# Moving the two activation-input loads (x for the first layernorm and x for the residual) from the SP queue to the ACT queue

A Trainium2 kernel in raw Bass, reviewed for correctness before it was run.

## The reference

~~~python
import numpy as np
import jax
import jax.numpy as jnp
def _softmax(x, axis=-1):
    return jax.nn.softmax(x, axis=axis)
def _gelu(x):
    return jax.nn.gelu(x, approximate=True)
def _silu(x):
    return jax.nn.silu(x)
def _sigmoid(x):
    return jax.nn.sigmoid(x)
def _layernorm(x, axis=-1, eps=1e-05):
    m = jnp.mean(x, axis=axis, keepdims=True)
    v = jnp.var(x, axis=axis, keepdims=True)
    return (x - m) / jnp.sqrt(v + eps)
def _scatter_add(tgt, idx, src, axis=0):
    return tgt.at[idx].add(src)
def _segment_sum(src, seg, n):
    return jax.ops.segment_sum(src, seg, n)
kernel_name = 'mk_adaln_d1_jaxref_r4_6c6e47'
def setup_inputs(seed: int=0):
    np.random.seed(seed)
    _w = jnp.asarray
    def _L0_attn_setup():
        import jax, jax.numpy as jnp
        import numpy as np
        D_MODEL = 256
        N_HEADS = 16
        HEAD_DIM = D_MODEL // N_HEADS
        NEG_INF = jnp.float32(-1e+30)
        def _alibi_causal_mask(S, dtype):
            q = jnp.arange(S)[:, None]
            k = jnp.arange(S)[None, :]
            return jnp.where(k <= q, -(q - k).astype(dtype), NEG_INF)
        key = jax.random.key(seed)
        ks = jax.random.split(key, 5)
        B, S, D = (4, 512, D_MODEL)
        scale = 1.0 / np.sqrt(D)
        x = jax.random.normal(ks[0], (B, S, D), dtype=jnp.float32)
        w_qkv = jax.random.normal(ks[1], (3 * D, D), dtype=jnp.float32) * scale
        b_qkv = jnp.zeros((3 * D,), dtype=jnp.float32)
        w_out = jax.random.normal(ks[2], (D, D), dtype=jnp.float32) * scale
        b_out = jnp.zeros((D,), dtype=jnp.float32)
        return {'x': x, 'w_qkv': w_qkv, 'b_qkv': b_qkv, 'w_out': w_out, 'b_out': b_out}
    _L0_attn_in = _L0_attn_setup()
    def _L0_ffn_setup():
        import jax, jax.numpy as jnp
        import numpy as np
        TOP_P = 0.3
        key = jax.random.key(seed)
        k1, k2, k3, k4 = jax.random.split(key, 4)
        B, S, D, H, E = (4, 1024, 256, 256, 8)
        x = jax.random.normal(k1, (B, S, D), dtype=jnp.float32)
        gate_W = jax.random.normal(k2, (E, D), dtype=jnp.float32) / np.float32(np.sqrt(D))
        expert_W = jax.random.normal(k3, (E, H, D), dtype=jnp.float32) / np.float32(np.sqrt(D))
        out_W = jax.random.normal(k4, (D, H), dtype=jnp.float32) / np.float32(np.sqrt(H))
        return {'x': x, 'gate_W': gate_W, 'expert_W': expert_W, 'out_W': out_W}
    _L0_ffn_in = _L0_ffn_setup()
    _L0_c = _w((lambda *s: np.random.randn(*s).astype(np.float32) * 0.05)(32, 256))
    _L0_wmod = _w((lambda *s: np.random.randn(*s).astype(np.float32) * 0.05)(256, 6 * 256) * 256 ** (-0.5))
    _d = {'L0_attn_x': _L0_attn_in['x'], 'L0_attn_w_qkv': _L0_attn_in['w_qkv'], 'L0_attn_b_qkv': _L0_attn_in['b_qkv'], 'L0_attn_w_out': _L0_attn_in['w_out'], 'L0_attn_b_out': _L0_attn_in['b_out'], 'L0_ffn_gate_W': _L0_ffn_in['gate_W'], 'L0_ffn_expert_W': _L0_ffn_in['expert_W'], 'L0_ffn_out_W': _L0_ffn_in['out_W'], 'L0_c': _L0_c, 'L0_wmod': _L0_wmod}
    _x0 = _d['L0_attn_x']
    _d['L0_attn_x'] = jax.random.normal(jax.random.fold_in(jax.random.key(seed), 1), (32, 512, 256), dtype=_x0.dtype)
    del _x0
    return _d
def reference(L0_attn_x, L0_attn_w_qkv, L0_attn_b_qkv, L0_attn_w_out, L0_attn_b_out, L0_ffn_gate_W, L0_ffn_expert_W, L0_ffn_out_W, L0_c, L0_wmod):
    def _L0_attn_ref(x, w_qkv, b_qkv, w_out, b_out):
        import jax, jax.numpy as jnp
        import numpy as np
        D_MODEL = 256
        N_HEADS = 16
        HEAD_DIM = D_MODEL // N_HEADS
        NEG_INF = jnp.float32(-1e+30)
        def _alibi_causal_mask(S, dtype):
            q = jnp.arange(S)[:, None]
            k = jnp.arange(S)[None, :]
            return jnp.where(k <= q, -(q - k).astype(dtype), NEG_INF)
        B, S, D = x.shape
        H, hd = (N_HEADS, HEAD_DIM)
        qkv = x @ w_qkv.T + b_qkv
        q, k, v = jnp.split(qkv, 3, axis=-1)
        q = q.reshape(B, S, H, hd).transpose(0, 2, 1, 3)
        k = k.reshape(B, S, H, hd).transpose(0, 2, 1, 3)
        v = v.reshape(B, S, H, hd).transpose(0, 2, 1, 3)
        scores = jnp.einsum('bhqd,bhkd->bhqk', q, k) / np.sqrt(hd)
        scores = scores + _alibi_causal_mask(S, scores.dtype)
        probs = jax.nn.softmax(scores, axis=-1)
        out = jnp.einsum('bhqk,bhkd->bhqd', probs, v)
        out = out.transpose(0, 2, 1, 3).reshape(B, S, D)
        return out @ w_out.T + b_out
    def _L0_ffn_ref(x, gate_W, expert_W, out_W):
        import jax, jax.numpy as jnp
        import numpy as np
        TOP_P = 0.3
        B, S, D = x.shape
        E = gate_W.shape[0]
        N = B * S
        p = jax.nn.softmax(jnp.einsum('bsd,ed->bse', x, gate_W), axis=-1).reshape(N, E)
        tpi = (p > TOP_P).astype(jnp.int32)
        cnt = jnp.sum(tpi[:, :, None] == jnp.arange(E)[None, None, :], axis=1)
        scale = cnt.astype(x.dtype) * p
        x2 = x.reshape(N, D)
        h = jnp.einsum('nd,ehd->neh', x2, expert_W)
        final = jnp.einsum('neh,ne->nh', h, scale)
        out = jnp.einsum('nh,dh->nd', final, out_W).reshape(B, S, D)
        return out
    x = L0_attn_x
    mod = (_silu(L0_c) @ L0_wmod).reshape(L0_c.shape[0], 6, 1, -1)
    sa, ca, ga, sb, cb, gb = (mod[:, 0], mod[:, 1], mod[:, 2], mod[:, 3], mod[:, 4], mod[:, 5])
    ga = (2 * (ga >= 0) - 1) * jnp.maximum(jnp.abs(ga), 0.25)
    gb = (2 * (gb >= 0) - 1) * jnp.maximum(jnp.abs(gb), 0.25)
    h = _layernorm(x, axis=-1) * (1 + ca) + sa
    x = x + ga * _L0_attn_ref(h, L0_attn_w_qkv, L0_attn_b_qkv, L0_attn_w_out, L0_attn_b_out)
    h = _layernorm(x, axis=-1) * (1 + cb) + sb
    x = x + gb * _L0_ffn_ref(h, L0_ffn_gate_W, L0_ffn_expert_W, L0_ffn_out_W)
    return x
_drawn_inputs = setup_inputs
def setup_inputs(seed=0):
    import zlib
    import numpy as np
    out = dict(_drawn_inputs(seed))
    spreads = {'L0_attn_b_qkv': (0.0, 0.294), 'L0_attn_b_out': (0.0, 0.32)}
    factors = {}
    for name, (base, spread) in spreads.items():
        noise = np.random.default_rng([zlib.crc32(name.encode()), seed]).standard_normal(out[name].shape)
        drawn = base * np.exp(spread * noise) if base else spread * noise
        out[name] = jnp.asarray(drawn.astype(out[name].dtype))
    for name, factor in factors.items():
        out[name] = (out[name] * factor).astype(out[name].dtype)
    return out
~~~

## The kernel before

This version passed the check below.

Parts that the change does not touch are left out, as marked.

~~~python
from contextlib import ExitStack
import numpy as np
import concourse.bass as bass
from concourse import mybir
F32 = mybir.dt.float32
F16 = mybir.dt.float16
BF16 = mybir.dt.bfloat16
ALU = mybir.AluOpType
ACT = mybir.ActivationFunctionType
AX = mybir.AxisListType
P = 128
WS = 16.0
FS = 4 * WS * WS
QONE = 64.0
EPS = 1e-5
TOP_P = 0.3
SLOTS = 16
PE_AT = {
    0: [(0, "out", 0, -2), (3, "ta", 0, 1)],
    1: [(0, "out", 1, -2), (3, "mt", 1, 0)],
    2: [(0, "ta", 1, 1), (2, "pv", 3, -1)],
    3: [],
    4: [(0, "qk", 0, 1), (0, "qk", 1, 1), (1, "t2", 0, -2)],
    5: [(1, "t2", 1, -2), (1, "v", 0, 1)],
    6: [(0, "mt", 2, 0), (2, "gate", 0, -2)],
    7: [(0, "pv", 0, 0), (3, "qk", 2, 1), (3, "moe", 0, -2)],
    8: [(3, "mt", 3, 0)],
    9: [(0, "qk", 3, 1), (3, "moe", 1, -2)],
    10: [],
    11: [(0, "pv", 1, 0), (3, "moe", 2, -2)],
    12: [],
    13: [(0, "moe", 3, -2)],
    14: [(0, "v", 1, 1), (0, "mt", 0, 1)],
    15: [(0, "pv", 2, 0)],
}
BANK = {("ta", 0): 1, ("ta", 1): 0, ("mt", 1): 1, ("qk", 0): 1, ("qk", 1): 0, ("t2", 0): 1, ("t2", 1): 0,
        ("mt", 2): 0, ("v", 0): 1, ("gate", 0): 0, ("qk", 2): 0, ("moe", 0): 1, ("mt", 3): 0, ("qk", 3): 1,
        ("moe", 1): 0, ("moe", 2): 0, ("moe", 3): 1, ("mt", 0): 1, ("v", 1): 0, ("out", 0): 0, ("out", 1): 0,
        ("pv", 0): 1, ("pv", 1): 1, ("pv", 2): 0, ("pv", 3): 1}
ACT_AT = {
    0: [(2, "hf_a", 0, 1)],
    1: [(0, "hh_a", 0, 1), (2, "negm", 1, 0), (2, "hf_a", 1, 1)],
    2: [(1, "hh_a", 1, 1), (2, "ou", 3, -1)],
    4: [(0, "qk_hi", 0, 1), (0, "qk_hi", 1, 1), (1, "hf_c", 0, -2), (1, "hh_c", 0, -2), (2, "hf_c", 1, -2),
        (3, "hh_c", 1, -2)],
    5: [(2, "negm", 2, 0)],
    6: [(0, "vst", 0, 1), (1, "gate_exp", 0, -2)],
    7: [(0, "ou", 0, 0), (1, "qk_hi", 2, 1), (2, "z0", 0, -2)],
    8: [(3, "negm", 3, 0)],
    9: [(0, "qk_hi", 3, 1), (3, "oh", 0, -1), (3, "z0", 1, -2)],
    10: [(1, "oh", 1, -1)],
    11: [(2, "ou", 1, 0)],
    12: [(2, "z0", 2, -2)],
    13: [(0, "z0", 3, -2)],
    14: [(0, "vst", 1, 1), (2, "negm", 0, 1), (3, "ou", 2, 0)],
}
DVE_AT = {
    0: [(0, "rmax", 1, 0), (0, "ot", 0, -2), (3, "bn_c", 0, -2), (3, "ot", 1, -2)],
    1: [(3, "bn_c", 1, -2)],
    2: [(1, "bn_c", 2, -2), (1, "bn_c", 3, -2), (2, "ag_c", 0, -2)],
    4: [(0, "qk_lo", 0, 1), (1, "qk_lo", 1, 1), (1, "invert", 0, -1)],
    5: [(0, "rmax", 2, 0)],
    6: [(1, "gate_max", 0, -2), (3, "gate_rest", 0, -2)],
    7: [(3, "bn_a", 0, 2), (3, "bn_a", 1, 2), (3, "rmax", 3, 0)],
    8: [(0, "qk_lo", 2, 1), (0, "zs", 0, -2)],
    10: [(0, "qk_lo", 3, 1), (1, "bn_a", 2, 2), (2, "zs", 1, -2), (2, "bn_a", 3, 2)],
    11: [(0, "ag_a", 0, 2)],
    12: [(3, "zs", 2, -2)],
    13: [(1, "zs", 3, -2), (1, "rmax", 0, 1)],
}
POOL_AT = {
    0: [(0, "hl_a", 0, 2), (0, "hl_a", 1, 2), (0, "norm_c", 0, -1), (0, "xg", 0, 0), (0, "hl_c", 0, -1),
        (0, "spread", 3, 1), (0, "hl_c", 1, -1), (0, "om", 0, 0), (0, "om", 1, 0), (0, "ol", 0, 0), (0, "ol", 1, 0),
        (0, "finish", 0, -1), (0, "norm_a", 0, 3)],
    1: [(0, "finish", 1, -1), (0, "x1", 0, 0), (0, "x1", 1, 0), (0, "spread", 0, 2), (0, "spread", 1, 2)],
    6: [(0, "spread", 2, 2)],
}
SP_AT = {
    0: [(0, "store_qk", 0, 2), (0, "store_qk", 1, 2), (0, "store_rz", 0, 0), (0, "load_stack", 0, 2),
        (0, "load_aug", 2, 1), (0, "load_rz", 0, 0), (0, "load_aug", 3, 1), (0, "load_stack", 1, 2),
        (0, "store_ou", 0, 1), (0, "store_qk", 3, 2), (0, "store_qk", 2, 2), (0, "load_c", 0, 1)],
    1: [(0, "load_stack", 2, 2), (0, "load_a", 0, 4), (0, "load_aug", 0, 2), (0, "store_ou", 1, 1), (0, "store_res", 0, -1),
        (0, "store_ou", 2, 1), (0, "load_gb", 0, 0), (0, "load_stack", 3, 2), (0, "load_ga", 0, 1),
        (0, "load_aug", 1, 2), (0, "store_ou", 3, 1)],
    2: [(0, "load_z", 0, 1), (0, "load_o", 0, 1)],
}
PE_END = {**PE_AT, 11: [(0, "pv", 1, 0)], 12: [(3, "out", 0, -1)], 13: [(3, "out", 1, -1)], 14: [], 15: [(3, "pv", 2, 0)]}
ACT_END = {**ACT_AT, 12: [], 13: [], 14: [], 15: [(3, "ou", 2, 0)]}
DVE_END = {**DVE_AT, 12: [(3, "ot", 0, -1)], 13: [(3, "ot", 1, -1)],
           14: [(3, "bn_c", 0, -1), (3, "bn_c", 1, -1), (3, "bn_c", 2, -1), (3, "bn_c", 3, -1), (3, "ag_c", 0, -1)]}
POOL_END = {**POOL_AT, 1: [(0, "x1", 0, 0), (0, "x1", 1, 0)]}
SP_END = {0: SP_AT[0], 1: [(0, "store_ou", 1, 1), (0, "store_ou", 2, 1)]}
C_LOADS, Q_LOADS, W_LOADS, X_LOADS = 2, 3, 6, 4
SILU, SILU_T, MOD_A, WQKV, FIRST, MOD_B, WO_P, WEIGHTS, EXPERTS, GAIN, ROWS = 3, 5, 7, 13, 15, 17, 19, 27, 31, 39, 41
LATE = {("gate", 0): GAIN, ("moe", 2): ROWS}
PE_SILU_T, PE_MOD_A, PE_QKV, PE_MOD_B, PE_TURNED, PE_LATE = 1, 2, 2, 6, 7, 7
HALF = 64
PARTS = 48
MX_ROWS = 49
ST_ROWS = 50
STACK_DMAS = 4
NEG = -1e30
def build(nc, x, w_qkv, b_qkv, w_out, b_out, gate_w, expert_w, out_w, cond, wmod,
          ident_d, mask_d, kaug_d, qaug_d, sel_d, out):
    NB, S, D = x.shape
    H, HD = 16, 16
    QT = S // P
    DC = D // P
    E = gate_w.shape[0]
    HP = H // 2
    assert (S, D, QT, DC) == (512, 256, 4, 2) and E == 8
    ctx = ExitStack()
    with ctx:
        def sb(name, shape, dt):
            return ctx.enter_context(nc.sbuf_tensor(name, shape, dt))
        def sem(name):
            return ctx.enter_context(nc.semaphore(name))
        def dram(name, shape, dt):
            return nc.dram_tensor(name, shape, dt, kind="Internal").ap()
        ps = ctx.enter_context(nc.psum_tensor("ps", [P, 8, 512], F32))
        ST, MX, MISC = 0, 3, 6
# ... lines 122 to 153 left out
        qk_st = sb("qk_st", [P, 2, 2, S], F16)
        ou = sb("ou", [P, 4, S], F32)
        oc = sb("oc", [P, DC, S], F32)
        zc = sb("zc", [64, P], F32)
        zr = sb("zr", [64, P], F32)
        rz = sb("rz", [P, DC, S], F32)
        om = sb("om", [P, DC, S], F32)
        oh = sb("oh", [P, DC, S], F16)
        ol = sb("ol", [P, DC, S], F16)
        xc = sb("xc", [P, QT, D], F32)
        xg = sb("xg", [P, QT, D], F32)
        ga_bc = sb("ga_bc", [P, 2, D], F32)
# ... lines 166 to 191 left out
        scl = sb("scl", [P, 2, QT], F32)
        z0 = sb("z0", [P, QT, D], F32)
        zs = sb("zs", [P, QT, D], F32)
        zg = sb("zg", [P, QT, D], F32)
# ... lines 196 to 238 left out
        for name in ("ld_c", "ld_m", "ld_q", "ld_w", "ld_x", "set_dve", "set_pe", "set_act", "set_ready", "rows_stored", "kaug_loaded",
                     "xa_loaded", "lna_stats", "lna_aggr", "lna_ready", "rsa_ready", "xna_ready",
                     "ta_ready", "hfa_ready", "hha_ready", "hla_ready", "qk_ready", "qk_hi", "qk_lo",
                     "qk_stored0", "qk_stored1", "qk_stored2", "qk_stored3", "stack_loaded0", "stack_loaded1",
# ... lines 243 to 245 left out
                     "zc_loaded", "oc_loaded", "zr_ready", "rz_stored", "rz_loaded", "om_ready", "oh_ready",
                     "ol_ready", "out_ready", "ot_ready", "x1_ready", "xc_loaded", "ga_loaded", "xg_ready",
                     "lnc_stats", "lnc_aggr", "lnc_ready", "rsc_ready", "xnc_ready", "gb_loaded",
                     "t2_ready", "hfc_ready", "hhc_ready", "hlc_ready", "gate_ready", "gate_step", "gate_exp",
                     "scl_ready", "sel_loaded", "zb_ready", "zg_last", "res_last", "last_rows", "moe_ready", "z0_ready", "zs_ready", "zg_ready", "res_ready", "res_stored"):
            sm(name)
# ... lines 252 to 254 left out
        READ = {"ta": ("hha_ready", 2), "qk": ("qk_lo", 4), "mt": ("nm_ready", 4), "t2": ("hhc_ready", 2),
                "gate": ("gate_step", 8), "moe": ("zs_ready", 4), "v": ("v_evicted", 2), "out": ("ot_ready", 2),
                "pv": ("ou_ready", 4)}
        LAST = NB - 1
        PRE = NB - 2
        TAIL = {("out", 0, PRE): (3, "mx_read", NB * 48), ("out", 1, PRE): (4, "mx_read", NB * 48),
# ... lines 261 to 268 left out
                ("moe", 2, LAST): (7, "hlc_ready", NB * 2), ("moe", 3, LAST): (2, "zs_ready", PRE * 4 + 1)}
        def x_of(b):
            return xb if b % 2 else xa
        def bank_of(name, n, b):
# ... lines 273 to 275 left out
        def iterations(eng, one, drain=None, end=0):
            for i in range(-2, NB + end if drain else NB + 2):
                one(i)
            if drain:
                drain()
        early = ("load_a", "bn_a", "ag_a", "norm_a")
        def play(i, t, table, steps, part=None, late={}):
            for place in range(4):
                for at, name, n, off in table.get(t, []):
                    if at == place and live(i + off) and not (name in early and i + off == 0):
                        steps[name](i + off, n)
                    elif at == place and i + off == -2 and (name, n) in late:
                        late[name, n]()
                if part is not None and place < 3:
                    part(i, t, place)
        SIDE = [(t, name, n, off) for t in range(SLOTS) for at, name, n, off in sorted(PE_AT.get(t, []), key=lambda x: x[0])]
# ... lines 292 to 304 left out
        CHUNK = [[(0, 0, 1), (1, 1, 1), (2, 2, 1), (3, 3, 1)], [(0, 1, 3), (2, 3, 1)], [(1, 2, 2)]]
        PCOL = {0: 4 * P, 1: 8 * P, 2: 7 * P}
        BLOCKS = [4, 4, 2]
        MX_AT = [(0, 5), (11, 1), (7, 1)]
        MOVES = [6, 2, 2]
        ROWS_AT = [[(0, 0, 1, 0), (1, 1, 1, 1), (2, 2, 1, 2), (3, 3, 1, 3)], [(3, 0, 3, 1), (2, 1, 1, 0)],
                   [(1, 0, 1, 0), (2, 0, 1, 1)]]
        def mask_key(u):
            return mk[:, u * P:(u + 1) * P]
        EYE = mk[:, 4 * P:4 * P + 4 * HALF]
        @block.sync
        def _(sp):
            def ld(name, dst, src, **kw):
                sp.dma_start(dst, src, **kw).then_inc(s[name], 16)
            ld("ld_c", c_nat, cond)
            ld("ld_c", ident[:], ident_d)
            sp.dma_start(xa[:], x[0].rearrange("(t p) d -> p t d", p=P)).then_inc(s["xa_loaded"], 16)
            wm = wmod.rearrange("(k p) n -> p k n", p=P)
            ld("ld_m", wm_nat[:, :, 0:2 * D], wm[:, :, 0:2 * D])
            ld("ld_q", wq_nat, w_qkv.rearrange("(k p) d -> p k d", p=P))
            ld("ld_q", b_raw, b_qkv[0:2 * D].rearrange("(c p) -> p c", p=P), allow_slow_non_contiguous=True)
            ld("ld_q", m_nat, mask_d)
            ld("ld_w", wm_nat[:, :, 3 * D:5 * D], wm[:, :, 3 * D:5 * D])
            ld("ld_w", wo_nat, w_out.rearrange("(k p) d -> p k d", p=P))
            ld("ld_w", ow_nat, out_w.rearrange("(k p) d -> p k d", p=P))
            ld("ld_w", g_nat, gate_w)
            for e in range(2):
                ld("ld_w", ex_nat[:, e], expert_w[e].rearrange("(k p) d -> p k d", p=P))
            for j in range(2):
                at = HALF * j + PARTS
                sp.dma_start(kz[at:at + 2, :, :], kaug_d).then_inc(s["kaug_loaded"], 16)
                sp.dma_start(qs[at:at + 1, :, :], qaug_d).then_inc(s["kaug_loaded"], 16)
            for n, part in enumerate((2, 5)):
                ld("ld_x", wg_nat[:, :, n, :], wm[:, :, part * D:(part + 1) * D])
            ld("ld_x", bo_bc, b_out.rearrange("(o d) -> o d", o=1).broadcast_to([NB, D]))
            ld("ld_x", bv[:], b_qkv[2 * D:3 * D].rearrange("(a c r) -> r a c", c=DC, r=HD), allow_slow_non_contiguous=True)
            sp.wait_ge(s["kaug_loaded"], 64)
            def load_a(b, _):
                wait(sp, "xna_ready", (b - 1) * QT)
                sp.dma_start(x_of(b)[:], x[b].rearrange("(t p) d -> p t d", p=P)).then_inc(s["xa_loaded"], 16)
            def store_qk(b, n):
                wait(sp, "qk_lo", b * 4 + n + 1)
                for g in (n // 2 * 2, n // 2 * 2 + 1):
                    wait(sp, f"stack_loaded{g}", b * STACK_DMAS * 16)
                both = 1 - n % 2
                sp.dma_start(qk_d[n % 2, n // 2, :, both:both + 2, :], qk_st[:, n % 2]).then_inc(
                    s[f"qk_stored{n}"], 16)
                sp.dma_start(qk_d[n % 2, n // 2, :, 2 * (n % 2), :], qk_st[:, n % 2, 0]).then_inc(s[f"qk_stored{n}"], 16)
            def load_stack(b, g):
                c, at = g // 2, 64 * (g % 2)
                wait(sp, f"qk_stored{2 * c}", (b + 1) * 32)
                wait(sp, f"qk_stored{2 * c + 1}", (b + 1) * 32)
                wait(sp, "st_ready", b * 48 - 48 + 12 * (g + 1))
                done = s[f"stack_loaded{g}"]
                pr = slice(2 * g, 2 * g + 2)
                src = qk_d[:, c, at:at + 64].rearrange("k (a j r) l t -> k a j (r l) t", a=2, j=2)
                for j in range(2):
                    rows = slice(HALF * j, HALF * j + PARTS)
                    sp.dma_start(qs[rows, pr, :], src[0, :, j].rearrange("a r t -> r a t")).then_inc(done, 16)
                    sp.dma_start(kz[rows, pr, :], src[1, :, j].rearrange("a r t -> r a t")).then_inc(done, 16)
                if (b, g) == (0, 0):
                    load_a(1, 0)
            def load_aug(b, g):
                wait(sp, "nm_ready", b * 4 + g + 1)
                sp.dma_start(qs[MX_ROWS::HALF, 2 * g:2 * g + 2, :].rearrange("j a (t q) -> j (a t) q", t=QT),
                             negm[:]).then_inc(s["aug_loaded"], 16)
            def last_rows():
                wait(sp, "va_ready", NB * 4)
                src = rows_d[LAST:NB, 0:2 * D].rearrange("o (k d) -> o k d", k=2).broadcast_to([P, 2, D])
                sp.dma_start(ga_last, src).then_inc(s["last_rows"], 16)
                sp.dma_start(gb_last, rows_d[LAST:NB, 2 * D:3 * D].broadcast_to([P, D])).then_inc(s["last_rows"], 16)
            def last_sums(g):
                wait(sp, "om_ready", LAST * 2)
                if g == 0:
                    sp.dma_start(sel, sel_d).then_inc(s["sel_loaded"], 16)
                wait(sp, "ou_ready", LAST * 4 + g + 1)
                wait(sp, "zr_ready", LAST)
                sp.dma_start(zc[HD * g:HD * (g + 1), :], ou[HD::32, g, :].rearrange("j (u t) -> j u t", u=QT)).then_inc(
                    s["zc_loaded"], 16)
                for j in range(4 if g < 3 else 2):
                    sp.dma_start(oc[2 * g + j // 2::8, j % 2, :], ou[32 * j:32 * j + HD, g, :]).then_inc(
                        s["oc_loaded"], 16)
            def store_ou(b, g):
                if b == LAST:
                    if g == 0:
                        last_rows()
                    last_sums(g)
                    return
                wait(sp, "ou_ready", b * 4 + g + 1)
                wait(sp, "oc_loaded", b * 16)
                wait(sp, "zc_loaded", b * 16)
                sp.dma_start(ou_d[P * g:P * (g + 1), :], ou[:, g, :]).then_inc(s["ou_stored"], 16)
            def load_z(b, _):
                if b == LAST:
                    return
                wait(sp, "ou_stored", (b + 1) * 64)
                wait(sp, "zr_ready", b)
                sp.dma_start(zc[:], ou_d.rearrange("(h r) (u t) -> h r u t", r=32, u=4)[:, 16]).then_inc(
                    s["zc_loaded"], 16)
            def load_o(b, _):
                if b == LAST:
                    return
                wait(sp, "ou_stored", (b + 1) * 64)
                wait(sp, "om_ready", b * 2)
                src = ou_d.rearrange("(h r) t -> r h t", r=32)[0:HD]
                sp.dma_start(oc[:].rearrange("p c t -> p (c t)"), src).then_inc(s["oc_loaded"], 16)
            def store_rz(b, _):
                if b == LAST:
                    return
                wait(sp, "zr_ready", b + 1)
                wait(sp, "rz_loaded", b * 16)
                sp.dma_start(rz_d.rearrange("h (u t) -> (h u) t", u=4), zr[:]).then_inc(s["rz_stored"], 16)
            def load_rz(b, _):
                if b == LAST:
                    return
                wait(sp, "rz_stored", (b + 1) * 16)
                wait(sp, "om_ready", b * 2)
                src = rz_d.rearrange("(o h) t -> o h t", o=1).broadcast_to([HD, H, S])
                sp.dma_start(rz[:].rearrange("p c t -> p (c t)"), src).then_inc(s["rz_loaded"], 16)
            def load_c(b, _):
                wait(sp, "xg_ready", b)
                sp.dma_start(xc[:], x[b].rearrange("(t p) d -> p t d", p=P)).then_inc(s["xc_loaded"], 16)
            def load_ga(b, _):
                if b == 0:
                    wait(sp, "set_dve", ROWS)
                    sp.dma_start(rows_d, mrow).then_inc(s["rows_stored"], 16)
                wait(sp, "ot_ready", b * 2)
                wait(sp, "rows_stored", 16)
                src = rows_d[b:b + 1, 0:2 * D].rearrange("o (k d) -> o k d", k=2).broadcast_to([P, 2, D])
                sp.dma_start(ga_bc[:], src).then_inc(s["ga_loaded"], 16)
            def load_gb(b, _):
                wait(sp, "zg_ready", b * 2)
                wait(sp, "rows_stored", 16)
                sp.dma_start(gb_bc[:], rows_d[b:b + 1, 2 * D:3 * D].broadcast_to([P, D])).then_inc(
                    s["gb_loaded"], 16)
            def store_res(b, _):
                wait(sp, "res_ready", (b + 1) * 2)
                sp.dma_start(out[b].rearrange("(t p) d -> p t d", p=P), res[:]).then_inc(s["res_stored"], 16)
            def drain():
                last_sums(3)
                store_res(PRE - 1, 0)
                load_gb(PRE, 0)
                store_res(PRE, 0)
                wait(sp, "res_ready", LAST * 2 + 1)
                sp.dma_start(out[LAST, 0:2 * P].rearrange("(t p) d -> p t d", p=P), res_l[:, 0:2, :]).then_inc(
                    s["res_stored"], 16)
                wait(sp, "res_last", 1)
                sp.dma_start(out[LAST, 2 * P:].rearrange("(t p) d -> p t d", p=P), res_l[:, 2:4, :]).then_inc(
                    s["res_stored"], 16)
            steps = dict(load_stack=load_stack, store_ou=store_ou, load_gb=load_gb, load_aug=load_aug, load_c=load_c,
                         store_qk=store_qk, load_a=load_a, load_z=load_z, load_o=load_o, load_ga=load_ga, store_rz=store_rz,
                         load_rz=load_rz, store_res=store_res)
            def one(i):
                for t in range(SLOTS):
                    play(i, t, SP_END if i == PRE else SP_AT, steps)
            iterations(sp, one, drain, -1)
            wait(sp, "res_stored", (NB + 1) * 16)
        @block.tensor
        def _(pe):
            mm = nc.tensor.matmul
            def turn(n, src, rows=P):
                return nc.tensor.transpose(ps[:, n // 4, (n % 4) * P:(n % 4) * P + rows], src, ident[0:rows, 0:rows])
            pe.wait_ge(s["ld_c"], C_LOADS * 16)
            pe.wait_ge(s["set_dve"], SILU)
            for c in range(DC):
                x_ = turn(22 + c, c_silu[:, c * P:(c + 1) * P], NB)
            x_.then_inc(s["set_pe"], 1)
            def modulation(bank, first, parts):
                for n, part in enumerate(parts):
                    for c in range(DC):
                        for k in range(DC):
                            col = part * D + c * P
                            x_ = mm(ps[:, bank, (2 * n + c) * NB:(2 * n + c + 1) * NB], wm_nat[:, k, col:col + P],
                                    c_silu_t[:, k, :], start=(k == 0), stop=(k == DC - 1))
                x_.then_inc(s["set_pe"], 1)
            pe.wait_ge(s["ld_m"], 16)
            pe.wait_ge(s["set_dve"], SILU_T)
            modulation(5, 0, (1, 0))
            pe.wait_ge(s["ld_q"], Q_LOADS * 16)
            for n in range(12):
                x_ = turn(n, wq_nat[:, n % 6, n // 6 * P:(n // 6 + 1) * P])
                if n % 4 == 3:
                    x_.then_inc(s["set_pe"], 1)
            def modulation_b():
# ... lines 489 to 551 left out
            def ta(b, n):
                dst = to("ta", n, b)
                wait(pe, "xna_ready", (b + 1) * QT)
                for t in range(QT):
                    x_ = nc.tensor.transpose(dst[:, t * P:(t + 1) * P], xn_a[:, t, n * P:(n + 1) * P], ident[:])
# ... lines 557 to 592 left out
            def out_(b, n):
                dst = to("out", n, b)
                wait(pe, "ol_ready", (b + 1) * 2)
                for u in range(2):
                    t = slice((2 * n + u) * P, (2 * n + u + 1) * P)
                    pairs = []
                    for c in range(DC):
                        pairs += [(oh[:, c, t], wo_hi[:, c, :]), (oh[:, c, t], wo_lo[:, c, :]),
                                  (ol[:, c, t], wo_hi[:, c, :])]
                    x_ = products(dst[:, u * D:(u + 1) * D], pairs)
# ... lines 603 to 688 left out
            def qk_first(b, n):
# ... lines 690 to 692 left out
                if (b, n) == (0, 1):
                    turn_weights()
            steps = dict(ta=ta, t2=t2, qk=qk_first, v=v_, mt=mt, out=out_, gate=gate, moe=moe, pv=weigh)
            def drain():
                weigh(LAST, 3)
# ... lines 698 to 712 left out
            def one(i):
                for t in range(SLOTS):
                    if (i, t) == (-1, 8):
# ... lines 716 to 718 left out
                        pe.wait_ge(s["kaug_loaded"], 64)
                    play(i, t, PE_END if i == LAST else PE_AT, steps, both, late)
            iterations(pe, one, drain)
        @block.scalar
        def _(act):
# ... lines 724 to 759 left out
                nc.scalar.activation(qk_st[:, k, 0, :], ps[:, MISC + BANK["qk", n], :], ACT.Identity,
                                     bias=bqk[:, 2 * k + n // 2:2 * k + n // 2 + 1]).then_inc(s["qk_hi"], 1)
            def vst_(b, n):
                wait(act, "v_ready", b * 2 + n + 1)
                wait(act, "va_ready", b * 4)
                nc.scalar.activation(vst[:, 2 * n:2 * n + 2, :],
                                     ps[:, MISC + BANK["v", n], :].rearrange("p (u d) -> p u d", u=2),
                                     ACT.Copy, scale=1.0 / WS).then_inc(s["v_evicted"], 1)
            def negm_(b, n):
                wait(act, "mt_ready", b * 4 + n + 1)
                wait(act, "aug_loaded", (b * 4 + n) * 16)
                nc.scalar.activation(negm[:], ps[0:16, MISC + BANK["mt", n], 0:P], ACT.Copy,
                                     scale=-1.0 / FS).then_inc(s["nm_ready"], 1)
            def z0_(b, n):
                wait(act, "moe_ready", b * 4 + n + 1)
                wait(act, "scl_ready", b + 1)
                wait(act, "zs_ready", b * 4)
                nc.scalar.activation(z0[:, n, :], ps[:, bank_of("moe", n, b), 0:D], ACT.Copy,
                                     scale=scl[:, 0, n:n + 1]).then_inc(s["z0_ready"], 1)
            def sums_out(b, g):
                wait(act, "pv_done", b * 4 + g + 1)
                if g == 0:
                    wait(act, "ou_stored", b * 64)
                nc.scalar.activation(ou[:, g, :], ps[:, MISC + BANK["pv", g], :], ACT.Copy).then_inc(s["ou_ready"], 1)
            def gate_exp(b, _):
                wait(act, "gate_step", b * 8 + 2)
                wait(act, "gate_step", b * 8)
                nc.scalar.activation(gexp[:], gsub[:], ACT.Exp, scale=1.0 / WS).then_inc(s["gate_exp"], 1)
            def o_hi(b, c):
                wait(act, "om_ready", b * 2 + c + 1)
                wait(act, "out_ready", b * 2)
                wait(act, "ol_ready", b * 2)
                nc.scalar.activation(oh[:, c, :], om[:, c, :], ACT.Copy).then_inc(s["oh_ready"], 1)
            def one(i):
                if i == 0:
                    act.wait_ge(s["set_dve"], WEIGHTS)
                for t in range(SLOTS):
                    play(i, t, ACT_END if i == LAST else ACT_AT, steps, lambda i, t, n: live(i) and exp(i, t, n))
            hf_a_, hh_a_ = turned("ta", "ta_ready", 0, hf_a, hh_a, "hfa_ready", "hha_ready", "hla_ready",
                                  [("v_ready", 2), ("qk_ready", 4)])
            hf_c_, hh_c_ = turned("t2", "t2_ready", 4, hf_c, hh_c, "hfc_ready", "hhc_ready", "hlc_ready",
                                  [("moe_ready", 4), ("gate_ready", 1)])
            steps = dict(hf_a=hf_a_, hh_a=hh_a_, hf_c=hf_c_, hh_c=hh_c_, qk_hi=qk_hi, vst=vst_, negm=negm_, z0=z0_,
                         ou=sums_out, gate_exp=gate_exp, oh=o_hi)
            def last_sums():
                act.wait_ge(s["ou_ready"], NB * 4)
                act.wait_ge(s["om_ready"], LAST * 2)
                for j in range(2, 4):
                    act.dma_start(oc[6 + j // 2::8, j % 2, :], ou[32 * j:32 * j + HD, 3, :]).then_inc(s["oc_loaded"], 16)
            def drain():
                sums_out(LAST, 3)
                last_sums()
                z0_(PRE - 1, 2)
                z0_(PRE - 1, 3)
                for n in range(2):
                    hf_c_(PRE, n)
                    hh_c_(PRE, n)
                o_hi(LAST, 0)
                o_hi(LAST, 1)
                gate_exp(PRE, 0)
                hh_c_(LAST, 0)
                hh_c_(LAST, 1)
                for n in range(QT):
                    z0_(PRE, n)
                gate_exp(LAST, 0)
                for n in range(QT):
                    z0_(LAST, n)
            iterations(act, one, drain)
        @block.vector
        def _(dve):
            v = nc.vector
            k = [0]
            def step(ins):
                k[0] += 1
                ins.then_inc(s["set_dve"], 1)
                dve.wait_ge(s["set_dve"], k[0])
            def stats(xt_, st, loaded, per, name, norm):
                def one_tile(b, t):
# ... lines 838 to 843 left out
                    else:
                        xt = x_of(b) if per == 16 else xt_
                        wait(dve, loaded, (b + 1) * 16 if per == 16 else b * 2 + t // 2 + 1)
                    wait(dve, norm, b * QT)
# ... lines 848 to 873 left out
            def zs_(b, n):
                wait(dve, "z0_ready", b * 4 + n + 1)
                wait(dve, "zg_ready", b * 2)
                v.scalar_tensor_tensor(zs[:, n, :], ps[:, bank_of("moe", n, b), D:2 * D], scl[:, 1, n:n + 1], z0[:, n, :],
                                       ALU.mult, ALU.add).then_inc(s["zs_ready"], 1)
            def did(b, m):
# ... lines 880 to 888 left out
            def gate_sum(b, _):
                wait(dve, "gate_exp", b + 1)
                v.tensor_reduce(gsum[:], gexp[:], AX.X, ALU.add).then_inc(s["gate_step"], 1)
                did(b, 3)
# ... lines 893 to 928 left out
            def invert(b, _):
                wait(dve, "zc_loaded", b * 16 + (64 if b == LAST else 16))
                wait(dve, "rz_stored", b * 16)
                v.reciprocal(zr[:], zc[:]).then_inc(s["zr_ready"], 1)
            steps = dict(
                bn_a=stats(xa, st_a, "xa_loaded", 16, "lna_stats", "xna_ready"),
                bn_c=stats(x1, st_c, "x1_ready", 2, "lnc_stats", "xnc_ready"),
                ag_a=aggregate(st_a, mv_a, ve_a, nm_a, ("lna_stats", "lna_aggr", "lna_ready"), "xna_ready", "rsa_ready"),
                ag_c=aggregate(st_c, mv_c, ve_c, nm_c, ("lnc_stats", "lnc_aggr", "lnc_ready"), "xnc_ready", "rsc_ready"),
                qk_lo=qk_lo, ot=ot_, zs=zs_, gate_max=gate_max, gate_rest=gate_rest, gate_sum=gate_sum, gate_p=gate_p,
# ... lines 939 to 950 left out
            for t in range(QT):
                steps["bn_a"](0, t)
            steps["ag_a"](0, 0)
            def mods(bank, first):
                for n in range(2):
# ... lines 956 to 1017 left out
            def qk_lo_first(b, n):
# ... lines 1019 to 1021 left out
                if (b, n) == (0, 1):
                    split_weights()
                    split_experts()
            steps["qk_lo"] = qk_lo_first
            def one(i):
                for t in range(SLOTS):
                    bm, pos = max_at(i, t)
                    play(i, t, DVE_END if i == LAST else DVE_AT, steps, lambda i, t, n: live(bm) and maxima(bm, pos, n), late)
            def last_om(c):
                b = LAST
# ... lines 1032 to 1048 left out
            def last_ol(c):
                b = LAST
                wait(dve, "oh_ready", b * 2 + c + 1)
                wait(dve, "out_ready", b * 2)
                v.tensor_tensor(ol[:, c, :], om[:, c, :], oh[:, c, :], ALU.subtract).then_inc(s["ol_ready"], 1)
            def last_x1(n):
                b = LAST
                wait(dve, "ot_ready", b * 2 + n + 1)
                wait(dve, "xg_ready", b + 1)
                v.tensor_tensor(x1_last[:, 2 * n:2 * n + 2, :], ot[:, 2 * n:2 * n + 2, :], xg[:, 2 * n:2 * n + 2, :],
                                ALU.add).then_inc(s["x1_ready"], 1)
# ... lines 1060 to 1082 left out
            def drain():
# ... lines 1084 to 1094 left out
                for t in range(QT):
                    steps["bn_c"](LAST, t)
                steps["ag_c"](LAST, 0)
                last_xn(2)
                last_xn(3)
# ... lines 1100 to 1113 left out
        def _(pool):
# ... lines 1115 to 1142 left out
            def o_lo(b, c):
                wait(pool, "oh_ready", b * 2 + c + 1)
                wait(pool, "out_ready", b * 2)
                q.tensor_tensor(ol[:, c, :], om[:, c, :], oh[:, c, :], ALU.subtract).then_inc(s["ol_ready"], 1)
            def add_bias(b, _):
                wait(pool, "xc_loaded", (b + 1) * 16)
                wait(pool, "ga_loaded", (b + 1) * 16)
                wait(pool, "x1_ready", b * 2)
                q.tensor_tensor(xg[:], xc[:], ga_bc[:, 1:2, :].broadcast_to([P, QT, D]), ALU.add).then_inc(s["xg_ready"], 1)
            def residual(b, n):
                x1_ = x1_pre if b == PRE else x1
                wait(pool, "ot_ready", b * 2 + n + 1)
                wait(pool, "xg_ready", b + 1)
                wait(pool, "lnc_stats", b * QT)
                wait(pool, "xnc_ready", b * QT)
                if b == PRE:
                    wait(pool, "xna_ready", NB * QT)
                else:
                    wait(pool, "res_ready", b * 2)
                q.tensor_tensor(x1_[:, 2 * n:2 * n + 2, :], ot[:, 2 * n:2 * n + 2, :], xg[:, 2 * n:2 * n + 2, :],
                                ALU.add).then_inc(s["x1_ready"], 1)
            def last_x1(n):
                b = LAST
                wait(pool, "ot_ready", b * 2 + n + 1)
                wait(pool, "xg_ready", b + 1)
                q.tensor_tensor(x1_last[:, 2 * n:2 * n + 2, :], ot[:, 2 * n:2 * n + 2, :], xg[:, 2 * n:2 * n + 2, :],
                                ALU.add).then_inc(s["x1_ready"], 1)
# ... lines 1170 to 1180 left out
            def one(i):
                for t in range(SLOTS):
                    play(i, t, POOL_END if i == PRE else POOL_AT, steps)
            steps = dict(
                norm_a=lambda b, _: norm(b, x_of(b), xn_a, ve_a, nm_a, rs_a, "lna_ready", "rsa_ready", "xna_ready", "ta_ready"),
                norm_c=lambda b, _: norm(b, x1_pre if b == PRE else x1, xn_c, ve_c, nm_c, rs_c, "lnc_ready", "rsc_ready", "xnc_ready", "t2_ready"),
                hl_a=lo_part("hfa_ready", "hha_ready", "hla_ready", hf_a, hh_a, hl_a, [("v_ready", 2), ("qk_ready", 4)]),
# ... lines 1188 to 1190 left out
            pool.wait_ge(s["set_ready"], 1)
            steps["norm_a"](0, 0)
            q.memset(va[:], 1.0)
            q.memset(mxp[:], -3e38).then_inc(s["set_ready"], 1)
            pool.wait_ge(s["set_ready"], 2)
            def last_bias():
                wait(pool, "xc_loaded", NB * 16)
                wait(pool, "last_rows", 32)
                wait(pool, "x1_ready", LAST * 2)
                q.tensor_tensor(xg[:], xc[:], ga_last[:, 1:2, :].broadcast_to([P, QT, D]), ALU.add).then_inc(s["xg_ready"], 1)
            def last_finish(n):
                b = LAST
# ... lines 1203 to 1212 left out
            def drain():
                steps["norm_c"](PRE, 0)
                last_bias()
                steps["hl_c"](PRE, 0)
                steps["hl_c"](PRE, 1)
                finish(PRE - 1, 1)
                last_x1(0)
# ... lines 1220 to 1224 left out
_INS = ["L0_attn_x", "L0_attn_w_qkv", "L0_attn_b_qkv", "L0_attn_w_out", "L0_attn_b_out", "L0_ffn_gate_W",
        "L0_ffn_expert_W", "L0_ffn_out_W", "L0_c", "L0_wmod"]
def constants():
# ... lines 1228 to 1231 left out
    eye = np.tile(np.where(row[:, None] == np.arange(HALF)[None, :], 1.0, 0.0), (1, 4))
# ... lines 1233 to 1239 left out
def kernel(**inputs):
# ... lines 1241 to 1245 left out
    args = [nc.dram_tensor(f"in_{name}", a.shape, mybir.dt.from_np(a.dtype), kind="ExternalInput").ap()
            for name, a in arrays.items()]
    shape = arrays["L0_attn_x"].shape
    out = nc.dram_tensor("out_0", shape, F32, kind="ExternalOutput").ap()
# ... lines 1250 to 1253 left out
~~~

## The change

The change relieves the crowded SP queue by issuing the per-batch loads of `x` from ScalarE's DMA queue. `load_a` (input of the first layernorm, double-buffered in `xa`/`xb`) goes to ACT slot 12 for batch i+3. `load_c` (the copy for the residual, in `xc`) goes to ACT slot 13 for batch i. The special call that loaded batch 1 after the first `load_stack` disappears, because offset 3 reaches batch 1 at i=-2. The waits that protect the buffers move along unchanged.

~~~diff
--- before.py
+++ after.py
@@ -49,10 +49,10 @@
     8: [(3, "negm", 3, 0)],
     9: [(0, "qk_hi", 3, 1), (3, "oh", 0, -1), (3, "z0", 1, -2)],
     10: [(1, "oh", 1, -1)],
     11: [(2, "ou", 1, 0)],
-    12: [(2, "z0", 2, -2)],
-    13: [(0, "z0", 3, -2)],
+    12: [(0, "load_a", 0, 3), (2, "z0", 2, -2)],
+    13: [(0, "z0", 3, -2), (0, "load_c", 0, 0)],
     14: [(0, "vst", 1, 1), (2, "negm", 0, 1), (3, "ou", 2, 0)],
 }
 DVE_AT = {
     0: [(0, "rmax", 1, 0), (0, "ot", 0, -2), (3, "bn_c", 0, -2), (3, "ot", 1, -2)],
@@ -77,16 +77,16 @@
 }
 SP_AT = {
     0: [(0, "store_qk", 0, 2), (0, "store_qk", 1, 2), (0, "store_rz", 0, 0), (0, "load_stack", 0, 2),
         (0, "load_aug", 2, 1), (0, "load_rz", 0, 0), (0, "load_aug", 3, 1), (0, "load_stack", 1, 2),
-        (0, "store_ou", 0, 1), (0, "store_qk", 3, 2), (0, "store_qk", 2, 2), (0, "load_c", 0, 1)],
-    1: [(0, "load_stack", 2, 2), (0, "load_a", 0, 4), (0, "load_aug", 0, 2), (0, "store_ou", 1, 1), (0, "store_res", 0, -1),
+        (0, "store_ou", 0, 1), (0, "store_qk", 3, 2), (0, "store_qk", 2, 2)],
+    1: [(0, "load_stack", 2, 2), (0, "load_aug", 0, 2), (0, "store_ou", 1, 1), (0, "store_res", 0, -1),
         (0, "store_ou", 2, 1), (0, "load_gb", 0, 0), (0, "load_stack", 3, 2), (0, "load_ga", 0, 1),
         (0, "load_aug", 1, 2), (0, "store_ou", 3, 1)],
     2: [(0, "load_z", 0, 1), (0, "load_o", 0, 1)],
 }
 PE_END = {**PE_AT, 11: [(0, "pv", 1, 0)], 12: [(3, "out", 0, -1)], 13: [(3, "out", 1, -1)], 14: [], 15: [(3, "pv", 2, 0)]}
-ACT_END = {**ACT_AT, 12: [], 13: [], 14: [], 15: [(3, "ou", 2, 0)]}
+ACT_END = {**ACT_AT, 12: [], 13: [(0, "load_c", 0, 0)], 14: [], 15: [(3, "ou", 2, 0)]}
 DVE_END = {**DVE_AT, 12: [(3, "ot", 0, -1)], 13: [(3, "ot", 1, -1)],
            14: [(3, "bn_c", 0, -1), (3, "bn_c", 1, -1), (3, "bn_c", 2, -1), (3, "bn_c", 3, -1), (3, "ag_c", 0, -1)]}
 POOL_END = {**POOL_AT, 1: [(0, "x1", 0, 0), (0, "x1", 1, 0)]}
 SP_END = {0: SP_AT[0], 1: [(0, "store_ou", 1, 1), (0, "store_ou", 2, 1)]}
@@ -338,11 +338,8 @@
                 ld("ld_x", wg_nat[:, :, n, :], wm[:, :, part * D:(part + 1) * D])
             ld("ld_x", bo_bc, b_out.rearrange("(o d) -> o d", o=1).broadcast_to([NB, D]))
             ld("ld_x", bv[:], b_qkv[2 * D:3 * D].rearrange("(a c r) -> r a c", c=DC, r=HD), allow_slow_non_contiguous=True)
             sp.wait_ge(s["kaug_loaded"], 64)
-            def load_a(b, _):
-                wait(sp, "xna_ready", (b - 1) * QT)
-                sp.dma_start(x_of(b)[:], x[b].rearrange("(t p) d -> p t d", p=P)).then_inc(s["xa_loaded"], 16)
             def store_qk(b, n):
                 wait(sp, "qk_lo", b * 4 + n + 1)
                 for g in (n // 2 * 2, n // 2 * 2 + 1):
                     wait(sp, f"stack_loaded{g}", b * STACK_DMAS * 16)
@@ -361,10 +358,8 @@
                 for j in range(2):
                     rows = slice(HALF * j, HALF * j + PARTS)
                     sp.dma_start(qs[rows, pr, :], src[0, :, j].rearrange("a r t -> r a t")).then_inc(done, 16)
                     sp.dma_start(kz[rows, pr, :], src[1, :, j].rearrange("a r t -> r a t")).then_inc(done, 16)
-                if (b, g) == (0, 0):
-                    load_a(1, 0)
             def load_aug(b, g):
                 wait(sp, "nm_ready", b * 4 + g + 1)
                 sp.dma_start(qs[MX_ROWS::HALF, 2 * g:2 * g + 2, :].rearrange("j a (t q) -> j (a t) q", t=QT),
                              negm[:]).then_inc(s["aug_loaded"], 16)
@@ -420,11 +415,8 @@
                 wait(sp, "rz_stored", (b + 1) * 16)
                 wait(sp, "om_ready", b * 2)
                 src = rz_d.rearrange("(o h) t -> o h t", o=1).broadcast_to([HD, H, S])
                 sp.dma_start(rz[:].rearrange("p c t -> p (c t)"), src).then_inc(s["rz_loaded"], 16)
-            def load_c(b, _):
-                wait(sp, "xg_ready", b)
-                sp.dma_start(xc[:], x[b].rearrange("(t p) d -> p t d", p=P)).then_inc(s["xc_loaded"], 16)
             def load_ga(b, _):
                 if b == 0:
                     wait(sp, "set_dve", ROWS)
                     sp.dma_start(rows_d, mrow).then_inc(s["rows_stored"], 16)
@@ -450,10 +442,10 @@
                     s["res_stored"], 16)
                 wait(sp, "res_last", 1)
                 sp.dma_start(out[LAST, 2 * P:].rearrange("(t p) d -> p t d", p=P), res_l[:, 2:4, :]).then_inc(
                     s["res_stored"], 16)
-            steps = dict(load_stack=load_stack, store_ou=store_ou, load_gb=load_gb, load_aug=load_aug, load_c=load_c,
-                         store_qk=store_qk, load_a=load_a, load_z=load_z, load_o=load_o, load_ga=load_ga, store_rz=store_rz,
+            steps = dict(load_stack=load_stack, store_ou=store_ou, load_gb=load_gb, load_aug=load_aug,
+                         store_qk=store_qk,  load_z=load_z, load_o=load_o, load_ga=load_ga, store_rz=store_rz,
                          load_rz=load_rz, store_res=store_res)
             def one(i):
                 for t in range(SLOTS):
                     play(i, t, SP_END if i == PRE else SP_AT, steps)
@@ -789,8 +781,14 @@
                 wait(act, "om_ready", b * 2 + c + 1)
                 wait(act, "out_ready", b * 2)
                 wait(act, "ol_ready", b * 2)
                 nc.scalar.activation(oh[:, c, :], om[:, c, :], ACT.Copy).then_inc(s["oh_ready"], 1)
+            def load_a(b, _):
+                wait(act, "xna_ready", (b - 1) * QT)
+                act.dma_start(x_of(b)[:], x[b].rearrange("(t p) d -> p t d", p=P)).then_inc(s["xa_loaded"], 16)
+            def load_c(b, _):
+                wait(act, "xg_ready", b)
+                act.dma_start(xc[:], x[b].rearrange("(t p) d -> p t d", p=P)).then_inc(s["xc_loaded"], 16)
             def one(i):
                 if i == 0:
                     act.wait_ge(s["set_dve"], WEIGHTS)
                 for t in range(SLOTS):
@@ -799,9 +797,9 @@
                                   [("v_ready", 2), ("qk_ready", 4)])
             hf_c_, hh_c_ = turned("t2", "t2_ready", 4, hf_c, hh_c, "hfc_ready", "hhc_ready", "hlc_ready",
                                   [("moe_ready", 4), ("gate_ready", 1)])
             steps = dict(hf_a=hf_a_, hh_a=hh_a_, hf_c=hf_c_, hh_c=hh_c_, qk_hi=qk_hi, vst=vst_, negm=negm_, z0=z0_,
-                         ou=sums_out, gate_exp=gate_exp, oh=o_hi)
+                         ou=sums_out, load_a=load_a, load_c=load_c, gate_exp=gate_exp, oh=o_hi)
             def last_sums():
                 act.wait_ge(s["ou_ready"], NB * 4)
                 act.wait_ge(s["om_ready"], LAST * 2)
                 for j in range(2, 4):
~~~

## The check

The check is the build for the chip, then a run in the instruction-level simulator with its race detector on. The run must end, and the outputs must be finite and agree with the reference within bounds. The ways it can end:

A. it passes
B. a data race: two accesses to the same memory (SBUF, PSUM or DRAM) that nothing orders, a PSUM bank conflict among them
C. a semaphore race: a wait that different increments can meet, or an increment or clear that is not ordered with a wait and can change what the wait sees
D. deadlock or hang: instructions wait on each other for ever, whether the build finds the cycle, the simulator stops, or the run times out
E. NaN or inf turns up in an output or on the way
F. wrong values: finite, but they differ from the reference by more than the check allows
G. a read of memory that was never written or still holds another tile's data, or an access out of bounds
H. the build refuses the kernel: no space, an operand or instruction that the hardware rules do not allow, or a check of the builder such as low-precision accumulation
I. the chip stops the program with an error

## The review, before the run

**Coverage.** `load_a` with offset 3 gives b=1 at i=-2, b=2 at i=-1, up to LAST at i=NB-4. Batch 0 stays in the SP prologue. `load_c` with offset 0 gives b=0..LAST, and `ACT_END` keeps it for i=LAST, so `last_bias` can reach `xc_loaded` NB*16. Counts match.

**Buffers.** `load_a(b)` overwrites `x_of(b-2)` after `wait(act, "xna_ready", (b - 1) * QT)`. That follows norm_a(b-2), and through `lna_ready` the statistics of b-2. `load_c(b)` waits `xg_ready` b, so the previous read of `xc` is over. Both are safe. One caveat is that `load_a(1)` now comes far earlier than before. If omitted lines place setup weights in `xb`, that is a data race.

**Deadlock.** `load_a(i+3)` needs norm_a(i+1). That needs ag_a(i+1) at DVE i-1 slot 11 and Pool work fed by ACT i-1. `load_c(i)` needs xg(i-1), which needs hh_a(i+1) from ACT i slot 2 and `ga_loaded`. Neither needs ACT beyond slot 12 of trip i. No cycle.

**`xc_loaded`.** `load_c(b)` is issued after xg(b-1), which itself waited `xc_loaded` b*16. One transfer is in flight at a time. Safe.

**`xa_loaded`.** This deserves the least trust. All loads share it, and bn_a(b) waits `(b + 1) * 16`. That threshold is meaningful only if load b+1 cannot increment before load b has landed. `xna_ready` does not give this: load_a(b+1) waits for norm_a(b-1), not for bn_a(b).

Before the change, SP order supplied the edge. `load_a(b+1)` followed `load_stack(b-1, 2)`, which waits on `qk_stored3`, hence on qk_lo(b-1,3) at DVE slot 10. That is behind bn_a(b,0) at slot 7 in DVE order. `load_a(1)` sat behind `load_stack(0,0)`, hence behind bn_a(0).

After the change, for i>=0, ACT slot 8 has negm(i,3). It needs mt(i,3), which needs rmax(i,3), and rmax stands behind bn_a(i+2,0) in DVE slot 7. So load_a(i+3) is ordered in steady state.

For i=-1, rmax(-1,3) and negm(-1,3) are not live. Before slot 12 ACT runs only hf_a/hh_a(0), qk_hi(0,0..3) and vst(0,0). The visible dependencies reach DVE through qk_lo(0,1) at slot 4, via `qk_st` reuse and PSUM bank 6. None visibly reaches slot 7. `load_a(2)` then waits only for `xna_ready` 4, which the Pool prologue's norm_a(0) supplies. So its +16 is unordered with DVE's bn_a(1,0) wait for 32. The value 32 can be reached by x[0] plus load 1, by x[0] plus all of load 2, or by x[0] plus part of each.

For i=-2, no other ACT step is live. `load_a(1)` has threshold 0, so it follows ACT setup directly. Unless an omitted setup wait stands behind bn_a(0), its +16 from the ACT queue competes with the SP load of x[0] for the wait of 16. DVE could then read `xa` before it lands.

Sharing the ACT queue does not repair load 1 against load 2. The Trainium skill's page "DMA: Bandwidth & Descriptors" says completion is not FIFO per issuing engine, and that two transfers in flight on one semaphore can satisfy a threshold early. The kernel respects this elsewhere with separate `qk_stored0..3` and `stack_loaded{g}`.

**Numerics, shapes, dtypes.** The same f32 copies and access patterns are used. `act.dma_start` is already used in `last_sums`. In simulated time load 1 probably lands well before load 2, so values would likely come out right. The fault is the missing order.

Chances: A 14%, B 12%, C 66%, D 3%, E 1%, F 2%, G 1%, H 1%, I 0%.

Forecast: C

## The result

The version failed with a semaphore race.

~~~text
SemaphoreRace: Activation (I-25952) increments semaphore 111:xa_loaded from 32 to 48 and is not ordered after DVE (I-32326)'s wait for it >= 32, which can be met by Activation (I-25929) (incremented it to 32) and also by this update: on hardware the wait may pass after either.
~~~

## The repair

A later version passed the same check. Against the failing version:

~~~diff
--- before.py
+++ after.py
@@ -778,18 +778,19 @@
                 wait(act, "gate_step", b * 8)
                 nc.scalar.activation(gexp[:], gsub[:], ACT.Exp, scale=1.0 / WS).then_inc(s["gate_exp"], 1)
             def o_hi(b, c):
                 wait(act, "om_ready", b * 2 + c + 1)
                 wait(act, "out_ready", b * 2)
                 wait(act, "ol_ready", b * 2)
                 nc.scalar.activation(oh[:, c, :], om[:, c, :], ACT.Copy).then_inc(s["oh_ready"], 1)
             def load_a(b, _):
                 wait(act, "xna_ready", (b - 1) * QT)
+                wait(act, "lna_stats", b * QT)
                 act.dma_start(x_of(b)[:], x[b].rearrange("(t p) d -> p t d", p=P)).then_inc(s["xa_loaded"], 16)
             def load_c(b, _):
                 wait(act, "xg_ready", b)
                 act.dma_start(xc[:], x[b].rearrange("(t p) d -> p t d", p=P)).then_inc(s["xc_loaded"], 16)
             def one(i):
                 if i == 0:
                     act.wait_ge(s["set_dve"], WEIGHTS)
                 for t in range(SLOTS):
                     play(i, t, ACT_END if i == LAST else ACT_AT, steps, lambda i, t, n: live(i) and exp(i, t, n))
~~~

## Why

The fault is the new ACT entry `12: [(0, "load_a", 0, 3), ...]` together with a `load_a` whose only guard is `wait(act, "xna_ready", (b - 1) * QT)`. That wait protects the buffer that is overwritten. It does not order the load after DVE's wait on the shared counter `xa_loaded` for the load before it.

**Counting.** The SP prologue load of `x[0]` takes `xa_loaded` from 0 to 16. ACT plays `load_a` at offset 3, so trip -2 issues `load_a(1)`, from 16 to 32, and trip -1 issues `load_a(2)`, from 32 to 48. The tool names two Activation updates with these values, so I-25929 is the transfer of batch 1 and I-25952 that of batch 2. A DVE threshold of 32 is `(b + 1) * 16` with b = 1, the wait in `bn_a(1, ·)`. Which tile's wait it was cannot be read off.

**Missing order.** `bn_a(1, 0)` stands at DVE trip -1, slot 7. `load_a(2)` stands at ACT trip -1, slot 12, and waits only for `xna_ready` of 4, that is `norm_a(0)` in the Pool prologue. In that ACT trip the batch -1 steps, `negm(-1, 3)` among them, are not live. Before slot 12 ACT runs the `hf_a`/`hh_a`, `qk_hi` and first `vst` steps of batch 0. The links these show back to DVE reach `qk_lo(0, 1)` at slot 4, not slot 7. Nothing therefore places the batch 2 increment after DVE's wait for batch 1, and the wait can be met by either update.

**Before the change.** SP played `load_a(2)` in trip -2, slot 1, after `load_stack(0, 2)`. That step waits for `qk_stored3`, whose store waits for `qk_lo(0, 3)` at DVE trip -1, slot 10. DVE had by then passed `bn_a(1, 0)`. The order was a side effect of the SP queue, and moving the load lost it.

**The repair.** The one added line, `wait(act, "lna_stats", b * QT)`, removes the fault. Given one `lna_stats` increment per tile, as the repair's `b * QT` and the like wait on `lnc_stats` in `residual` suggest, `load_a(2)` now waits for 8. All statistics of batches 0 and 1 are then done, so every DVE wait for 32 has passed. For each b, load b is issued only after the reads that waited for load b-1, so at most one load is in flight on the counter. This is a cure, since it adds the real dependency.

It adds no cycle: `load_a(i+3)` at ACT slot 12 needs `bn_a(i+2, 3)` at DVE slot 10 of the same trip (for trip -2, in DVE's setup), and the repaired version passed. `xna_ready` stays as the buffer guard.

The move of `load_c`, with the `ACT_END` entry for it, has no part in the reported fault. `load_c(b)` waits for `xg_ready` of b, which already follows the earlier `xc_loaded` wait.

**Not settled.** Whether `load_a(1)` was ordered after DVE's wait for 16 depends on ACT setup that is left out. The repair orders it as well, through `lna_stats` of 4. It is not shown whether later trips raced; `negm(i, 3)` probably ordered them through `rmax(i, 3)`.

## On a chip

Harm is possible but depends on timing. The Trainium skill's page "DMA: Bandwidth & Descriptors" says that two DMAs in flight on one semaphore can fill a threshold early, so DVE could compute the batch 1 statistics from an `xb` not yet fully landed, with no error raised. ACT runs batch 0 steps of trip -1 between the two loads, so load 1 has probably landed by then; no chip run is shown.

## The review in hindsight

The review named the right class, counter, loads and wait. The step that decided it was to ask what orders load b+1 after the wait for load b, and to find that "`xna_ready` does not give this". It then did not stop at the steady state, where `negm(i, 3)` seems to supply the order. It replayed trip -1 with the `live` condition applied and saw that "rmax(-1,3) and negm(-1,3) are not live". That leaves exactly the pair in the tool's message, batch 1's wait for 32 against batch 2's increment.

It also explained why the old version passed, through the SP order behind `load_stack` and `qk_stored3`.

Its second suspicion, `load_a(1)` against the wait for 16, was stated with the proviso that omitted setup lines might order it. The tool's message names only the later pair. The caveat about setup data in `xb` is not settled for the failing version; the repaired version passed, but there `load_a(1)` also waits for `lna_stats` of 4. Nothing shown contradicts a step of the argument.

## What to carry to other kernels

When a DMA moves to another engine's queue, list what the old queue's program order gave it besides its own waits, and state as a wait each edge that is still needed. For a semaphore shared by successive loads, check that load b+1 is issued only after a consumer has passed its wait for load b; a wait that guards the buffer's reuse need not give this. Replay the first trips of a pipelined schedule, where steps that order the steady state may not yet be live.
